# A change to a kernel

A Trainium2 kernel in raw Bass. Each change is traced through the code before it is run; then its result is given, and at the end why.

## The inputs

From the reference program:

~~~python
kernel_name = 'mk_vit_tower_d1_tok_img768_r4_afa6cb'
~~~

The reference program's inputs, by name, type and shape:

~~~text
x: float32 [8, 3, 128, 128]
L0_tok_ln_gamma: float32 [3840]
L0_tok_ln_beta: float32 [3840]
L0_tok_w: float32 [3840, 192]
L0_tok_b: float32 [192]
L0_attn_qkv_w: float32 [576, 192]
L0_attn_qkv_b: float32 [576]
L0_attn_out_w: float32 [192, 192]
L0_attn_out_b: float32 [192]
L0_ffn_router_w: float32 [8, 192]
L0_ffn_w1: float32 [8, 192, 768]
L0_ffn_b1: float32 [8, 768]
L0_ffn_w2: float32 [8, 768, 192]
L0_ffn_b2: float32 [8, 192]
~~~

## The kernel

This version passes the check below. Parts that the changes do not touch are left out, as marked.

~~~python
from contextlib import ExitStack
import concourse.bass as bass
from concourse import mybir
F32 = mybir.dt.float32
F32R = mybir.dt.float32r
U32 = mybir.dt.uint32
ALU = mybir.AluOpType
ACT = mybir.ActivationFunctionType
AX_X = mybir.AxisListType.X
P = 128
PATCH = 16
LN_EPS = 1e-5
HEADS = 12
STRIDE = 8
NEG = -1e30
def vit_tower(nc, x, tok_gamma, tok_beta, tok_w, tok_b, qkv_w, qkv_b, out_w, out_b,
              router_w, w1, b1, w2, b2, out):
    B, C, IMG, _ = x.shape
    D = tok_w.shape[1]
    E, _, F = w1.shape
    GRID = IMG // PATCH
    S = GRID * GRID
    T = B * S
    TT = T // P
    HD = D // HEADS
    NK = S // STRIDE
    SHIFTS = 5
    FEAT = SHIFTS * C * PATCH * PATCH
    QR = PATCH // 2
    REM = D - P
    FC = F // P
    SPAN = 3 * D + D + E
    OUT0, ROUT0 = 3 * D, 4 * D
    WROWS = 96
    HALO = 112
    NX = 8
    LMH = 2 * D + 2
    HIGH0 = D + 2
    STAGE = 2 * F + FC * D
    assert (D, HD, S, T, E, F) == (192, 16, 64, 512, 8, 768)
    with ExitStack() as ctx:
        def sb(name, shape, dt=F32):
            return ctx.enter_context(nc.sbuf_tensor(name, shape, dt))
        def sem(name):
            return ctx.enter_context(nc.semaphore(name))
        ps = ctx.enter_context(nc.psum_tensor("ps", [P, 8, 512], F32))
        BAND0 = 160
        band = sb("band", [P, 432])
# ... lines 49 to 51 left out
        ones_f = sb("ones_f", [P, P])
        ones_r = sb("ones_r", [P, P], F32R)
# ... lines 54 to 67 left out
        halo_g = early[:, C * QR * IMG:].rearrange("p (k w r) -> p k w r", k=2, w=GRID)
        gb_nat = sb("gb_nat", [P, 2, 3, SHIFTS * C])
        gb = sb("gb", [P, 2, SHIFTS, 3 * C])
        gb_halo = sb("gb_halo", [P, 2, 2])
        shifted = sb("shifted", [P, SHIFTS * 2 * C * D])
        wsh = shifted[:, :].rearrange("p (s h n) -> p s h n", s=SHIFTS, h=2)
        merge = sb("merge", [P, (2 * C + 4) * D])
        w_sum = merge[:, 0:2 * C * D].rearrange("p (h c n) -> p h c n", h=2, c=C)
        w_halo = merge[:, 2 * C * D:(2 * C + 2) * D].rearrange("p (k n) -> p k n", k=2)
        wm_halo = merge[:, (2 * C + 2) * D:].rearrange("p (k n) -> p k n", k=2)
        big_r = sb("big_r", [P, 2 * NX * T], F32R)
        xh = big_r[:, 0:NX * T].rearrange("p (k t) -> p k t", k=NX)
        xl = big_r[:, NX * T:].rearrange("p (k t) -> p k t", k=NX)
        sq = sb("sq", [P, 3, 2, T])
        halo = sb("halo", [P, 4 * T])
        x_halo = halo[:, 0:2 * T].rearrange("p (k t) -> p k t", k=2)
        sq_halo = halo[:, 2 * T:].rearrange("p (k t) -> p k t", k=2)
        W1H, W1L, W1R, W2S = 0, F, 2 * F, 3 * F
        wsplit = [sb(f"wsplit{i}", [P, 3 * F + FC * 2 * D], F32R) for i in range(2)]
        wlmh = wsplit[1][:, 0:NX * LMH].rearrange("p (k n) -> p k n", k=NX)
        stage0 = sb("stage0", [P, STAGE])
        staged = [stage0[:, :], early[:, 0:STAGE]]
        mcol = sb("mcol", [P, 2, 2])
        u_part = sb("u_part", [P, D])
        u_sum = sb("u_sum", [P, D])
        bias_row = sb("bias_row", [P, D])
        tokb_row = sb("tokb_row", [P, D])
# ... lines 95 to 101 stand in the diff
        t_b, hb, acc = (raw[:, n * TT * D:(n + 1) * TT * D].rearrange("p (t d) -> p t d", t=TT) for n in range(3))
        wat = sb("wat", [P, 3, SPAN], F32R)
        b1raw = sb("b1raw", [E * FC, P])
        b1t = sb("b1t", [P, E * FC])
        b2sb = sb("b2sb", [E, D])
        bqk = sb("bqk", [P, 4])
        bn = sb("bn", [P, 2, TT, 6])
        mv = sb("mv", [P, 2, TT, 2])
# ... lines 110 to 113 left out
        tiles = [a.rearrange("p (w q x) -> p w q x", w=GRID, q=QR)
# ... lines 115 to 142 left out
        lg = sb("lg", [P, TT, E])
        ex = sb("ex", [P, TT, E])
        top = sb("top", [P, TT, 8])
        topi = sb("topi", [P, TT, 8], U32)
        topf = sb("topf", [P, TT, 8])
        oh = sb("oh", [P, 2, TT, E])
        gs = sb("gs", [P, 2, TT])
# ... lines 150 to 156 stand in the diff
        c_halo0, c_gath0, c_pool, c_band, c_shiftm, c_ones, c_mask = (
            sem(n) for n in ("c_halo0", "c_gath0", "c_pool", "c_band", "c_shiftm", "c_ones", "c_mask"))
        s_gbps, s_gb, s_m, s_gather = sem("s_gbps"), sem("s_gb"), sem("s_m"), sem("s_gather")
        s_xt, s_xhi, s_xlo, s_xsq, s_sqsum = (sem(n) for n in ("s_xt", "s_xhi", "s_xlo", "s_xsq", "s_sqsum"))
        s_ht, s_hcopy, s_hedge, s_hhi, s_hlo, s_hsq = (
            sem(n) for n in ("s_ht", "s_hcopy", "s_hedge", "s_hhi", "s_hlo", "s_hsq"))
        s_merge, s_whi, s_wlo = sem("s_merge"), sem("s_whi"), sem("s_wlo")
        s_watps, s_wathi, s_watlo = sem("s_watps"), sem("s_wathi"), sem("s_watlo")
        s_beta, s_emb, s_sumsq = sem("s_beta"), sem("s_emb"), sem("s_sumsq")
        s_stat, s_pow, s_u, s_urow = sem("s_stat"), sem("s_pow"), sem("s_u"), sem("s_urow")
        s_t1, s_t2, s_h = sem("s_t1"), sem("s_t2"), sem("s_h")
        s_bn, s_mv, s_ve, s_rs, s_n = (sem(n) for n in ("s_bn", "s_mv", "s_ve", "s_rs", "s_n"))
        s_hb, s_tile, s_vs, s_vssb = sem("s_hb"), sem("s_tile"), sem("s_vs"), sem("s_vssb")
        s_nt, s_nhi, s_nlo = sem("s_nt"), sem("s_nhi"), sem("s_nlo")
# ... lines 171 to 173 left out
        s_kb, s_prod, s_near, s_sps, s_sc, s_mx, s_sub, s_exp = (
            sem(n) for n in ("s_kb", "s_prod", "s_near", "s_sps", "s_sc", "s_mx", "s_sub", "s_exp"))
        s_rden, s_ptps, s_pt, s_pv, s_pvn, s_o = (
            sem(n) for n in ("s_rden", "s_ptps", "s_pt", "s_pv", "s_pvn", "s_o"))
        s_ao = sem("s_ao")
        s_at, s_ahi, s_alo, s_op, s_h2 = (sem(n) for n in ("s_at", "s_ahi", "s_alo", "s_op", "s_h2"))
        s_n2t, s_n2hi, s_n2lo = sem("s_n2t"), sem("s_n2hi"), sem("s_n2lo")
        s_rt, s_gmax, s_gsub, s_gexp, s_gtop, s_gidx, s_goh, s_gden, s_gate = (
            sem(n) for n in ("s_rt", "s_gmax", "s_gsub", "s_gexp", "s_gtop", "s_gidx", "s_goh", "s_gden", "s_gate"))
        s_gtps, s_gt, s_b2, s_acc0 = sem("s_gtps"), sem("s_gt"), sem("s_b2"), sem("s_acc0")
        s_mm1, s_gelu, s_ghi, s_glo, s_mm2 = (sem(n) for n in ("s_mm1", "s_gelu", "s_ghi", "s_glo", "s_mm2"))
        s_w1hi, s_w2hi, s_w1lo, s_w2lo = (sem(n) for n in ("s_w1hi", "s_w2hi", "s_w1lo", "s_w2lo"))
        s_acc = sem("s_acc")
        s_evl, s_w1m, s_dve = sem("s_evl"), sem("s_w1m"), sem("s_dve")
# ... lines 188 to 195 stand in the diff
        WGROUPS = [(0, 0, 4, 0), (1, 0, 4, 0), (0, 4, 4, 384), (1, 4, 4, 384)]
        XGROUPS = 2 * C
        def gather_halo(eng, k):
            px = img.rearrange("p c q (w x) -> p w c q x", x=PATCH)
            g = nc.gpsimd if k == 0 else nc.vector
            q_edge = QR - 1 if k == 0 else 0
            g.tensor_copy(halo_g[:, k, 1:GRID, 0:3 * QR].rearrange("p w (c q) -> p w c q", c=C),
                          px[:, 0:GRID - 1, :, :, PATCH - 1]).then_inc(s_gather, 1)
            g.tensor_copy(halo_g[:, k, 0:GRID - 1, 3 * QR:6 * QR].rearrange("p w (c q) -> p w c q", c=C),
                          px[:, 1:GRID, :, :, 0]).then_inc(s_gather, 1)
            g.tensor_copy(halo_g[:, k, :, 64:HALO].rearrange("p w (c x) -> p w c x", c=C),
# ... lines 207 to 210 left out
        def split_low(pool, e, slot):
# ... lines 212 to 216 left out
            nc.gpsimd.tensor_tensor(ws[REM:P, W1R:W1R + F], st[REM:P, F:2 * F],
                                    ws[REM:P, W1R:W1R + F].bitcast(F32), ALU.subtract).then_inc(s_w1lo, 1)
# ... lines 219 to 221 left out
            nc.gpsimd.tensor_tensor(w2v[:, :, 0:D], st[:, 2 * F:].rearrange("p (c n) -> p c n", c=FC),
                                    w2v[:, :, D:].bitcast(F32), ALU.subtract).then_inc(s_w2lo, 1)
        def copy(o, a):
            return nc.scalar.activation(o, a, ACT.Copy)
        def split_high_w1(slot):
            st, ws = staged[slot], wsplit[slot]
            copy(ws[:, W1H:W1H + F], st[:, 0:F]).then_inc(s_w1hi, 1)
            copy(ws[:, W1R:W1R + F], st[:, F:2 * F]).then_inc(s_w1hi, 1)
        def split_high_w2(slot):
# ... lines 231 to 263 stand in the diff
            for n, (a, b) in enumerate(order):
# ... lines 265 to 272 stand in the diff
            sp.dma_start(st[:, 0:F], w1e[:, 0:P, :].rearrange("o p f -> (o p) f")).then_inc(d_stage[slot], 16)
            for half in range(2):
                sp.dma_start(st[half * REM:half * REM + REM, F:2 * F],
                             w1e[:, P:D, :].rearrange("o p f -> (o p) f")).then_inc(d_stage[slot], 16)
# ... lines 277 to 288 stand in the diff
            for b in range(B):
# ... lines 290 to 311 stand in the diff
            load_expert(sp, 1, 1)
            with sp.Fori(1, E // 2) as i:
                for slot in range(2):
                    sp.wait_ge(s_w1lo, i * 2 + slot - 1)
                    sp.wait_ge(s_w2lo, i * 2 + slot - 1)
                    load_expert(sp, i * 2 + slot, slot)
            for t in range(TT):
                sp.wait_ge(s_acc, E * TT + t + 1)
                sp.dma_start(out[t * 2:t * 2 + 2].rearrange("b s d -> (b s) d"),
                             acc[:, t]).then_inc(d_out, 16)
# ... lines 322 to 330 stand in the diff
                step[0] += 1
                ins.then_inc(c_pool, 1)
                pool.wait_ge(c_pool, step[0])
            then(nc.gpsimd.memset(band[:], 0.0))
            then(nc.gpsimd.affine_select(out=band[:], in_=band[:], compare_op=ALU.not_equal, fill=1.0,
                                         base=BAND0, pattern=[[-1, 432]], channel_multiplier=1))
            nc.gpsimd.tensor_copy(from_right[:], band[:, BAND0 + 1:BAND0 + 1 + P]).then_inc(c_band, 1)
            then(nc.gpsimd.tensor_copy(from_left[:], band[:, BAND0 - 1:BAND0 - 1 + P]))
            pool.wait_ge(c_band, 1)
            nc.gpsimd.memset(from_right[:, :].rearrange("p (q x) -> p q x", x=PATCH)[:, :, PATCH - 1:PATCH],
# ... lines 341 to 346 stand in the diff
            nc.gpsimd.memset(ones_f[:], 1.0).then_inc(c_ones, 1)
            nc.gpsimd.memset(neg_half[:], -0.5).then_inc(c_ones, 1)
            nc.gpsimd.memset(nt[:, :, 0:NT0].bitcast(F32), 0.0).then_inc(c_ones, 1)
            for tile, n, w in ((head_of_row, 8, HD),):
                then(nc.gpsimd.memset(tile[:], 1.0))
                then(nc.gpsimd.affine_select(out=tile[:], in_=tile[:], compare_op=ALU.is_ge, fill=0.0,
                                             base=0, pattern=[[-w, n]], channel_multiplier=1))
                then(nc.gpsimd.affine_select(out=tile[:], in_=tile[:], compare_op=ALU.is_ge, fill=0.0,
                                             base=w - 1, pattern=[[w, n]], channel_multiplier=-1))
            then(nc.gpsimd.memset(head_of_key[:], 0.0))
            for j in range(NK):
                then(nc.gpsimd.affine_select(out=head_of_key[:], in_=head_of_key[:], compare_op=ALU.not_equal,
                                             fill=1.0, base=-HEADS * j, pattern=[[-1, HEADS]],
                                             channel_multiplier=1))
            then(nc.gpsimd.memset(key_rep[:], 0.0))
            then(nc.gpsimd.affine_select(out=key_rep[:], in_=key_rep[:], compare_op=ALU.not_equal, fill=1.0,
                                         base=0, pattern=[[-NK, B], [-1, NK], [0, HEADS]],
                                         channel_multiplier=1))
            then(nc.gpsimd.memset(group[:], 1.0))
            then(nc.gpsimd.affine_select(out=group[:], in_=group[:], compare_op=ALU.is_ge, fill=0.0,
                                         base=0, pattern=[[-8, 16]], channel_multiplier=1))
            then(nc.gpsimd.affine_select(out=group[:], in_=group[:], compare_op=ALU.is_ge, fill=0.0,
                                         base=7, pattern=[[8, 16]], channel_multiplier=-1))
# ... lines 370 to 376 left out
            then(nc.gpsimd.affine_select(out=near[:], in_=near[:], compare_op=ALU.not_equal, fill=NEG,
                                         base=0, pattern=[[-1, 2], [-8, 16]], channel_multiplier=1))
            then(nc.gpsimd.affine_select(out=near[:, 1], in_=near[:, 1], compare_op=ALU.not_equal, fill=NEG,
                                         base=0, pattern=[[-S, 16]], channel_multiplier=1))
            for e in range(E):
                nc.gpsimd.memset(iota_e[:, e:e + 1], float(e)).then_inc(c_mask, 1)
            for c in range(1, C):
                pool.wait_ge(s_xsq, 2 * c + 2)
                for half in range(2):
                    if c > 1:
                        pool.wait_ge(s_sqsum, 2 * (c - 2) + half + 1)
                    nc.gpsimd.tensor_tensor(sq[:, 0, half], sq[:, 0, half], sq[:, c, half],
                                            ALU.add).then_inc(s_sqsum, 1)
            pool.wait_ge(s_hsq, 1)
            nc.gpsimd.tensor_tensor(sq_halo[0:HALO, 0], sq_halo[0:HALO, 0], sq_halo[0:HALO, 1],
                                    ALU.add).then_inc(s_sqsum, 1)
            pool.wait_ge(c_ones, 4)
            pool.wait_ge(s_stat, 1)
            nc.gpsimd.tensor_tensor(st4[:, 5], st4[:, 4], neg_half[:], ALU.pow).then_inc(s_pow, 1)
            for t in range(TT):
                pool.wait_ge(s_ve, t + 1)
                nc.gpsimd.tensor_tensor(rs[:, 0, t:t + 1], ve[:, 0, t:t + 1], neg_half[:, 0:1],
                                        ALU.pow).then_inc(s_rs, 1)
            split_low(pool, 0, 0)
            pool.wait_ge(d_rows, 16 * 3)
            pool.wait_ge(s_h, TT)
            nc.gpsimd.tensor_tensor(hb[:], h[:], outb_row[:, :].unsqueeze(1).broadcast_to([P, TT, D]),
                                    ALU.add).then_inc(s_hb, 1)
            for t in range(TT):
                pool.wait_ge(s_ve, TT + t + 1)
                nc.gpsimd.tensor_tensor(rs[:, 1, t:t + 1], ve[:, 1, t:t + 1], neg_half[:, 0:1],
                                        ALU.pow).then_inc(s_rs, 1)
            split_low(pool, 1, 1)
            with pool.Fori(1, E // 2) as i:
                for slot in range(2):
                    split_low(pool, i * 2 + slot, slot)
        @block.scalar
        def _(act):
            gv = tok_gamma.rearrange("(h p k) -> p h k", h=2, k=SHIFTS * C)
# ... lines 416 to 422 stand in the diff
                c, wh = g // 2, g % 2
                act.wait_ge(s_xt, g + 1)
                src = ps[:, XB[g], :].rearrange("p (w r k) -> p k r w", w=4, k=2)
                for out_t, s_done in ((xh, s_xhi), (sq, s_xsq)):
                    if out_t is xh:
                        dst = xh[:, c:2 * C:C, :]
                    else:
                        dst = sq[:, c]
                    dst = dst.rearrange("p k (r w) -> p k r w", w=GRID)[:, :, :, 4 * wh:4 * wh + 4]
                    nc.scalar.activation(dst, src, ACT.Copy if out_t is xh else ACT.Square).then_inc(s_done, 1)
            for k in range(2):
                for wh in range(2):
                    act.wait_ge(s_ht, 2 * k + wh + 1)
                    src = ps[:, HB[2 * k + wh], :].rearrange("p (w b y h) -> p h b y w", w=4, b=B, h=2)
                    dst = x_halo[:, k].rearrange("p (b y w) -> p b y w", b=B, y=GRID)[:, :, :, 4 * wh:4 * wh + 4]
                    copy(dst[0:64], src[0:64, k]).then_inc(s_hcopy, 1)
                    to, of = ((1, 0), (0, 1))[k]
                    rows = GRID - 1
                    copy(dst[64:HALO, :, to:to + rows], src[64:HALO, 1 - k, :, of:of + rows]).then_inc(s_hcopy, 1)
            act.wait_ge(s_hcopy, 8)
# ... lines 443 to 464 stand in the diff
                act.wait_ge(ps_ready, 2)
# ... lines 466 to 471 stand in the diff
                                 bias=bqk[0:REM, 1:2]).then_inc(s_qtsb, 1)
            act.wait_ge(s_qt, 3)
            nc.scalar.activation(kts[:, 0], ps[:, 3, 0:S], ACT.Identity, bias=bqk[:, 2:3]).then_inc(s_qtsb, 1)
            nc.scalar.activation(kts[0:REM, 1], ps[0:REM, 3, S:2 * S], ACT.Identity,
                                 bias=bqk[0:REM, 3:4]).then_inc(s_qtsb, 1)
            act.wait_ge(s_vs, 1)
            copy(v_s[:], ps[0:S, 4, 0:D]).then_inc(s_vssb, 1)
            for t in range(TT):
                b0 = 3 * (t % 2)
                act.wait_ge(s_tok, t + 1)
                copy(kv[:, t, 0], ps[:, b0, 0:2 * D]).then_inc(s_kvsb, 1)
                copy(kv[:, t, 1], ps[:, b0 + 1, 0:2 * D]).then_inc(s_kvsb, 1)
                copy(qtok[:, t], ps[:, b0 + 2, 0:D]).then_inc(s_kvsb, 1)
# ... lines 485 to 521 left out
        def _(pe):
# ... lines 523 to 526 left out
            def shift(n):
                return band[:, BAND0 + n:BAND0 + n + P]
            for half in range(2):
                for s in range(SHIFTS):
                    dst = ps[:, 0, (half * SHIFTS + s) * 9:(half * SHIFTS + s) * 9 + 9]
                    mats = [[(half, ident)], [(half, from_right[:])], [(half, from_left[:])],
                            [(half, shift(PATCH))], [(half, shift(-PATCH))]][s]
                    if s == 3 and half == 0:
                        mats = mats + [(1, shift(PATCH - P))]
                    if s == 4 and half == 1:
                        mats = mats + [(0, shift(P - PATCH))]
# ... lines 538 to 543 stand in the diff
                c, wh = g // 2, g % 2
                for w in range(4):
                    wx = 4 * wh + w
                    mm = nc.tensor.transpose(ps[:, XB[g], w * P:(w + 1) * P],
                                             tiles[c][:, wx].rearrange("p q x -> p (q x)"), ident)
                mm.then_inc(s_xt, 1)
            pe.wait_ge(s_gather, 2 * GATHERS)
            for n in range(4):
                k, wh = n // 2, n % 2
                pe.wait_ge(s_xsq, n + 1)
                pe.wait_ge(s_xlo, n + 1)
# ... lines 555 to 569 stand in the diff
                if r0:
                    mm = nc.tensor.transpose(ps[:, WB[n], 384:384 + E], wraw[0:E, 8, rem * P:(rem + 1) * P],
                                             ident[0:E, 0:E])
# ... lines 573 to 624 stand in the diff
                        if r == 0:
                            pe.wait_ge(ready, count(t))
                        mm = nc.tensor.transpose(ps[:, banks[r], t * P:(t + 1) * P], src[:, t, r * P:(r + 1) * P],
                                                 ident)
                    mm.then_inc(done, 1)
            pe.wait_ge(s_watlo, 4)
            pe.wait_ge(s_wathi, 5)
            pe.wait_ge(s_stat, 1)
            transposes(n1, s_n, lambda t: 2 * t + 2, (5, 6), s_nt)
            def nx(cols):
                return lambda a: nt[:, a, cols]
            def wx_(cols):
                return lambda b: wat[:, b, cols]
            every = slice(NT0, NT0 + T)
# ... lines 639 to 739 left out
            for t in range(TT):
                mm = nc.tensor.transpose(ps[0:E, AB[0], t * P:(t + 1) * P], gates[:, t], ident)
            mm.then_inc(s_gtps, 1)
            pe.wait_ge(s_gt, 1)
            for t in range(TT):
                nc.tensor.matmul(ps[:, AB[t], 0:D], gt[:, t], b2sb[:], start=True, stop=True).then_inc(s_b2, 1)
            def steps(i, last):
                for j in range(2 * FC):
                    if j + LAG < 2 * FC:
                        layer1(i, j + LAG)
                    elif not last:
                        layer1(i + 1, j + LAG - 2 * FC)
                    layer2(i, j)
            with pe.Fori(0, E // 2 - 1) as i:
                steps(i, False)
            steps(E // 2 - 1, True)
        @block.vector
# ... lines 757 to 766 stand in the diff
            nc.vector.tensor_copy(wlmh[:, 0:2 * C, D:D + 2].rearrange("p (h c) k -> p h c k", h=2),
                                  mcol[:, :, :].unsqueeze(2).broadcast_to([P, 2, C, 2])).then_inc(s_m, 1)
            dve.wait_ge(c_ones, 4)
            nc.vector.tensor_copy(wlmh[0:HALO, 2 * C:NX, D:D + 2],
                                  ones_f[0:HALO, 0:4].rearrange("p (k n) -> p k n", k=2)).then_inc(s_m, 1)
            nc.vector.tensor_copy(ones_r[:], ones_f[:]).then_inc(s_m, 1)
            dve.wait_ge(d_img, 16 * B)
            dve.wait_ge(c_gath0, 1)
            retile(nc.vector.tensor_copy, 0)
            gather_halo(dve, 1)
            halo_rows = x_halo[64:HALO].rearrange("p k (b y w) -> p k b y w", b=B, y=GRID)
            nc.vector.memset(halo_rows[:, 0, :, 0], 0.0).then_inc(s_hedge, 1)
            nc.vector.memset(halo_rows[:, 1, :, GRID - 1], 0.0).then_inc(s_hedge, 1)
            for g in range(XGROUPS):
                c, wh = g // 2, g % 2
                dve.wait_ge(s_xt, g + 1)
                dve.wait_ge(s_xhi, g + 1)
                dve.wait_ge(s_xsq, g + 1)
                src = ps[:, XB[g], :].rearrange("p (w r k) -> p k r w", w=4, k=2)
                def part(tensor):
                    return tensor[:, c:2 * C:C, :].rearrange("p k (r w) -> p k r w", w=GRID)[
                        :, :, :, 4 * wh:4 * wh + 4]
                tt(part(xl), src, part(xh).bitcast(F32), ALU.subtract).then_inc(s_xlo, 1)
# ... lines 790 to 804 stand in the diff
                        gam = gb[:, half, s, c:c + 1]
                        if s == 0:
                            ins = nc.vector.tensor_scalar(dst, src, gam, None, ALU.mult)
                        else:
                            dve.wait_ge(s_merge, half * C * SHIFTS + (s - 1) * C + c + 1)
                            ins = nc.vector.scalar_tensor_tensor(out=dst, in0=src, scalar=gam, in1=dst,
# ... lines 811 to 819 stand in the diff
                tt(wlmh[:, ch, 0:D], w_sum[:, half], wlmh[:, ch, HIGH0:].bitcast(F32),
                   ALU.subtract).then_inc(s_wlo, 1)
            dve.wait_ge(s_whi, 3)
            ch = slice(2 * C, NX)
            tt(wlmh[0:HALO, ch, 0:D], wm_halo[0:HALO], wlmh[0:HALO, ch, HIGH0:].bitcast(F32),
               ALU.subtract).then_inc(s_wlo, 1)
            n_chain = [0]
            def link(ins):
                n_chain[0] += 1
                ins.then_inc(s_dve, 1)
                dve.wait_ge(s_dve, n_chain[0])
            dve.wait_ge(s_beta, 1)
            dve.wait_ge(d_rows, 16 * 3)
            tt(bias_row[:], ps[:, BETAB, 0:D], tokb_row[:], ALU.add).then_inc(s_urow, 1)
            dve.wait_ge(s_emb, 2)
            link(nc.vector.tensor_scalar(st4[:, 0].unsqueeze(2), ps[:, EMB0:EMB0 + TT, D:D + 1], -1.0 / FEAT, None,
                                         ALU.mult))
# ... lines 837 to 843 stand in the diff
            dve.wait_ge(s_urow, 2)
            for t in range(TT):
                nc.vector.scalar_tensor_tensor(out=t_a[:, t], in0=u_sum[:], scalar=st4[:, 0, t:t + 1],
                                               in1=ps[:, EMB0 + t, HIGH0:LMH], op0=ALU.mult,
                                               op1=ALU.add).then_inc(s_t1, 1)
            for t in range(TT):
                dve.wait_ge(s_t1, t + 1)
                tt(t_b[:, t], t_a[:, t], ps[:, EMB0 + t, 0:D], ALU.add).then_inc(s_t2, 1)
            dve.wait_ge(s_pow, 1)
            for t in range(TT):
# ... lines 854 to 859 stand in the diff
                    dve.wait_ge(ready, t + 1)
                    nc.vector.bn_stats(bn[:, which, t], src[:, t]).then_inc(s_bn, 1)
                for t in range(TT):
                    dve.wait_ge(s_bn, base + t + 1)
                    nc.vector.bn_aggr(mv[:, which, t], bn[:, which, t]).then_inc(s_mv, 1)
                for t in range(TT):
                    dve.wait_ge(s_mv, base + t + 1)
                    nc.vector.tensor_scalar(ve[:, which, t:t + 1], mv[:, which, t, 1:2], LN_EPS, None,
                                            ALU.add).then_inc(s_ve, 1)
                for t in range(TT):
                    dve.wait_ge(s_rs, base + t + 1)
                    for o, a, n in ((0, 0, D), (D, P, REM)):
                        nc.vector.tensor_scalar(dst[:, t, o:o + n], src[:, t, a:a + n], mv[:, which, t, 0:1],
# ... lines 873 to 1016 left out
~~~

## The check

Each version is built for the chip and then run in the instruction-level simulator with its race detector on. The run must end, and the outputs must be finite and agree with the reference within bounds. A version can fail by a data race, a semaphore race, a deadlock, NaN or inf, wrong values, a read of memory that it has not written, or a refusal by the build. The simulator fills memory that was never written with NaN and refuses most reads of bytes that still belong to an earlier tile.

## Change 1, to the kernel above

~~~diff
--- before.py
+++ after.py
@@ -95,7 +95,10 @@
         qkvb_row = sb("qkvb_row", [P, 3 * D])
         outb_row = sb("outb_row", [P, D])
         st4 = sb("st4", [P, 6, TT])
-        h = sb("h", [P, TT, D])
+        h_raw = sb("h", [P, TT * D])
+        h = h_raw[:, :].rearrange("p (t d) -> p t d", t=TT)
+        PICK0, PICKW = HALO - QR, 2 * HALO - QR
+        pick_left, pick_right, pick_last = (h_raw[:, n * PICKW:(n + 1) * PICKW] for n in range(3))
         t_a = sb("t_a", [P, TT, D])
         raw = sb("raw", [P, 9 * 2 * P])
         wraw = raw[0:WROWS, :].rearrange("p (n d) -> p n d", n=9)
@@ -150,7 +153,8 @@
         gates = sb("gates", [P, TT, E])
         gt = halo[0:E, 0:T].rearrange("e (t p) -> e t p", t=TT)
         d_img, d_gb, d_halo_w = sem("d_img"), sem("d_gb"), sem("d_halo_w")
-        d_wsh = [sem("d_wsh0"), sem("d_wsh1")]
+        d_wsh = [[sem(f"d_wsh{half}_{s}") for s in range(SHIFTS)] for half in range(2)]
+        d_bqk, c_edge, c_pick, s_wdup = sem("d_bqk"), sem("c_edge"), sem("c_pick"), sem("s_wdup")
         d_rows, d_small = sem("d_rows"), sem("d_small")
         d_stage = [sem("d_stage0"), sem("d_stage1")]
         d_out = sem("d_out")
@@ -188,8 +192,10 @@
         block = ctx.enter_context(nc.Block())
         XB = [1, 2, 3, 4, 5, 6]
         HB = [1, 2, 3, 4]
-        WB = [5, 6, 0, 5]
-        EMB0, SQB, UB, BETAB = 1, 6, 0, 7
+        WB = [5, 6, 5, 6]
+        EMB0, SQB, UB, BETAB = 1, 7, 0, 7
+        SQ0 = 256
+        GBH0 = 96
         LAG = 3
         HPB = [0, 1, 2, 3]
         AB = [4, 5, 6, 7]
@@ -231,33 +237,21 @@
             st, ws = staged[slot], wsplit[slot]
             copy(ws[:, W2S:].rearrange("p (c n) -> p c n", c=FC)[:, :, D:],
                  st[:, 2 * F:].rearrange("p (c n) -> p c n", c=FC)).then_inc(s_w2hi, 1)
-        def small_dmas(act):
+        def small_dmas(sp):
             def every(ap):
                 return ap.unsqueeze(0).broadcast_to([P, ap.shape[0]])
-            act.wait_ge(c_halo0, 2)
-            for gi, vec in enumerate((tok_gamma, tok_beta)):
-                v = vec.rearrange("(y x s c) -> y x s c", y=PATCH, x=PATCH, s=SHIFTS)
-                for k in range(2):
-                    for r0, n, src in halo_rows_of(v, k):
-                        act.dma_start(gb_halo[r0:r0 + n, gi, k:k + 1], src.unsqueeze(1),
-                                      allow_slow_non_contiguous=True).then_inc(d_halo_w, 16)
-            wv = qkv_w.rearrange("(n p) d -> p n d", p=WROWS)
-            ov = out_w.rearrange("(n p) d -> p n d", p=WROWS)
-            for dst, src in ((wraw[:, 0:6], wv), (wraw[:, 6:8], ov)):
-                act.dma_start(dst[:, :, 0:D], src).then_inc(d_small, 16)
-                act.dma_start(dst[:, :, D:], src[:, :, P:D]).then_inc(d_small, 16)
-            act.dma_start(wraw[0:E, 8, 0:D], router_w).then_inc(d_small, 16)
-            act.dma_start(wraw[0:E, 8, D:], router_w[:, P:D]).then_inc(d_small, 16)
-            act.dma_start(b1raw[:], b1.rearrange("e (c p) -> (e c) p", p=P)).then_inc(d_small, 16)
-            act.dma_start(b2sb[:], b2).then_inc(d_small, 16)
+            sp.dma_start(wraw[:, 0:6, 0:D], qkv_w.rearrange("(n p) d -> p n d", p=WROWS)).then_inc(d_small, 16)
+            sp.dma_start(wraw[:, 6:8, 0:D], out_w.rearrange("(n p) d -> p n d", p=WROWS)).then_inc(d_small, 16)
+            sp.dma_start(wraw[0:E, 8, 0:D], router_w).then_inc(d_small, 16)
+            sp.dma_start(b1raw[:], b1.rearrange("e (c p) -> (e c) p", p=P)).then_inc(d_small, 16)
+            sp.dma_start(tokb_row[:], every(tok_b)).then_inc(d_rows, 16)
+            sp.dma_start(qkvb_row[:], every(qkv_b)).then_inc(d_rows, 16)
+            sp.dma_start(outb_row[:], every(out_b)).then_inc(d_rows, 16)
             for n, (o, m) in enumerate(((0, P), (P, REM), (D, P), (D + P, REM))):
-                act.dma_start(bqk[0:m, n:n + 1], qkv_b[o:o + m].unsqueeze(1),
-                              allow_slow_non_contiguous=True).then_inc(d_small, 16)
-            act.dma_start(tokb_row[:], every(tok_b)).then_inc(d_rows, 16)
-            act.dma_start(qkvb_row[:], every(qkv_b)).then_inc(d_rows, 16)
-            act.dma_start(outb_row[:], every(out_b)).then_inc(d_rows, 16)
-        SMALL_DMAS = 12
-        GB_HALO_DMAS = 2 * 2 * 3 * C
+                sp.dma_start(bqk[0:m, n:n + 1], qkv_b[o:o + m].unsqueeze(1),
+                             allow_slow_non_contiguous=True).then_inc(d_bqk, 16)
+            sp.dma_start(b2sb[:], b2).then_inc(d_bqk, 16)
+        SMALL_DMAS, BQK_DMAS = 4, 5
         def triple(dst, x_of, w_of, x_stationary):
             order = ((0, 0), (0, 1), (1, 0), (2, 2), (3, 2)) if x_stationary else \
                 ((0, 0), (1, 0), (0, 1), (2, 2), (3, 2))
@@ -265,8 +259,7 @@
                 lhs, rhs = (x_of(a), w_of(b)) if x_stationary else (w_of(b), x_of(a))
                 mm = nc.tensor.matmul(dst, lhs, rhs, start=(n == 0), stop=(n == 4))
             return mm
-        WSH_DMAS = [7, 7]
-        HALO_W_DMAS = 2 * 3 * C
+        HALO_W_DMAS = 3 * C
         def load_expert(sp, e, slot):
             st = staged[slot]
             w1e, w2e = w1[bass.ds(e, 1)], w2[bass.ds(e, 1)]
@@ -277,12 +270,6 @@
             sp.dma_start(st[:, 2 * F:].rearrange("p (c n) -> p c n", c=FC),
                          w2e.rearrange("o (c p) n -> (o p) c n", p=P)).then_inc(d_stage[slot], 16)
         STAGE_DMAS = 4
-        def halo_rows_of(v, k):
-            y, s = ((0, 3), (PATCH - 1, 4))[k]
-            for c in range(C):
-                yield QR * c, QR, v[k * QR:(k + 1) * QR, 0, 1, c]
-                yield 3 * QR + QR * c, QR, v[k * QR:(k + 1) * QR, PATCH - 1, 2, c]
-                yield 64 + PATCH * c, PATCH, v[y, :, s, c]
         @block.sync
         def _(sp):
             wv = tok_w.rearrange("(p k) e -> p (k e)", k=SHIFTS * C)
@@ -290,22 +277,23 @@
                 sp.dma_start(img[b * 2 * GRID:(b + 1) * 2 * GRID],
                              x[b].rearrange("c (r q) w -> r c q w", q=QR)).then_inc(d_img, 16)
             OFF = [0, 1, -1, PATCH, -PATCH]
+            sp.wait_ge(c_edge, 4)
             for half in range(2):
                 for s in range(SHIFTS):
                     lo = half * P + OFF[s]
                     first, last = max(0, lo), min(2 * P, lo + P)
-                    a, z = first - lo, last - lo
-                    cols = slice(s * C * D, (s + 1) * C * D)
-                    sp.dma_start(wsh[a:z, s, half], wv[first:last, cols]).then_inc(d_wsh[half], 16)
-                    if a > 0:
-                        sp.dma_start(wsh[0:a, s, half], wv[0:a, cols]).then_inc(d_wsh[half], 16)
-                    if z < P:
-                        sp.dma_start(wsh[z:P, s, half], wv[0:P - z, cols]).then_inc(d_wsh[half], 16)
-            sp.wait_ge(c_halo0, 2)
-            pv = tok_w.rearrange("(y x s c) e -> y x s c e", y=PATCH, x=PATCH, s=SHIFTS)
-            for k in range(2):
-                for r0, n, src in halo_rows_of(pv, k):
-                    sp.dma_start(w_halo[r0:r0 + n, k], src).then_inc(d_halo_w, 16)
+                    sp.dma_start(wsh[first - lo:last - lo, s, half],
+                                 wv[first:last, s * C * D:(s + 1) * C * D]).then_inc(d_wsh[half][s], 16)
+            sp.wait_ge(c_halo0, 1)
+            pv = tok_w.rearrange("(k y x s c) e -> y x s c k e", k=2, x=PATCH, s=SHIFTS, c=C)
+            last_row = ((PATCH - 1) * PATCH * SHIFTS + 1) * C
+            for c in range(C):
+                sp.dma_start(w_halo[QR * c:QR * (c + 1)], pv[:, 0, 1, c]).then_inc(d_halo_w, 16)
+                sp.dma_start(w_halo[QR * (C + c):QR * (C + c + 1)], pv[:, PATCH - 1, 2, c]).then_inc(d_halo_w, 16)
+                above_below = bass.AP(tensor=tok_w.tensor, offset=(3 * C + c) * D,
+                                      ap=[[SHIFTS * C * D, PATCH], [last_row * D, 2], [1, D]])
+                sp.dma_start(w_halo[64 + PATCH * c:64 + PATCH * (c + 1)], above_below).then_inc(d_halo_w, 16)
+            small_dmas(sp)
             sp.wait_ge(s_xt, XGROUPS)
             load_expert(sp, 0, 0)
             sp.wait_ge(s_ht, 4)
@@ -322,9 +310,6 @@
             sp.wait_ge(d_out, 16 * TT)
         @block.gpsimd
         def _(pool):
-            nc.gpsimd.memset(w_halo[:], 0.0).then_inc(c_halo0, 1)
-            nc.gpsimd.memset(gb_halo[:], 0.0).then_inc(c_halo0, 1)
-            nc.gpsimd.memset(halo_g, 0.0).then_inc(c_gath0, 1)
             nc.gpsimd.memset(gb_nat[:, :, 2, :], 1.0).then_inc(c_ones, 1)
             step = [0]
             def then(ins):
@@ -341,6 +326,14 @@
                              0.0).then_inc(c_shiftm, 1)
             nc.gpsimd.memset(from_left[:, :].rearrange("p (q x) -> p q x", x=PATCH)[:, :, 0:1],
                              0.0).then_inc(c_shiftm, 1)
+            then(nc.gpsimd.memset(h_raw[:, 0:3 * PICKW], 0.0))
+            for pick, base, per in ((pick_left, PICK0 * PATCH, PATCH),
+                                    (pick_right, PICK0 * PATCH - (PATCH - 1), PATCH),
+                                    (pick_last, PICK0 - (P - PATCH), 1)):
+                nc.gpsimd.affine_select(out=pick, in_=pick, compare_op=ALU.not_equal, fill=1.0, base=base,
+                                        pattern=[[-per, PICKW]], channel_multiplier=1).then_inc(c_pick, 1)
+            nc.gpsimd.memset(halo_g, 0.0).then_inc(c_gath0, 1)
+            pool.wait_ge(c_gath0, 1)
             pool.wait_ge(d_img, 16 * B)
             retile(nc.gpsimd.tensor_copy, 2)
             gather_halo(pool, 0)
@@ -416,7 +409,6 @@
             bv = tok_beta.rearrange("(h p k) -> p h k", h=2, k=SHIFTS * C)
             act.dma_start(gb_nat[:, :, 0, :], gv).then_inc(d_gb, 16)
             act.dma_start(gb_nat[:, :, 1, :], bv).then_inc(d_gb, 16)
-            small_dmas(act)
             act.wait_ge(d_img, 16 * B)
             retile(copy, 1)
             for g in range(XGROUPS):
@@ -443,22 +435,25 @@
             act.wait_ge(s_hedge, 2)
             copy(xh[0:HALO, 2 * C:NX], x_halo[0:HALO]).then_inc(s_hhi, 1)
             nc.scalar.activation(sq_halo[0:HALO], x_halo[0:HALO], ACT.Square).then_inc(s_hsq, 1)
+            for half in range(2):
+                act.wait_ge(s_merge, C * SHIFTS * (half + 1))
+                copy(wlmh[:, half * C:half * C + C, HIGH0:], w_sum[:, half]).then_inc(s_whi, 1)
+            act.wait_ge(s_merge, 2 * C * SHIFTS + 2)
+            copy(wlmh[0:HALO, 2 * C:NX, HIGH0:], wm_halo[0:HALO]).then_inc(s_whi, 1)
+            act.wait_ge(d_small, 16 * SMALL_DMAS)
+            copy(wraw[:, 0:8, D:], wraw[:, 0:8, P:D]).then_inc(s_wdup, 1)
+            copy(wraw[0:E, 8, D:], wraw[0:E, 8, P:D]).then_inc(s_wdup, 1)
+            act.wait_ge(s_emb, 2)
+            copy(u_part[:], ps[:, UB, 0:D]).then_inc(s_u, 1)
             for n, (rem, _, _, col) in enumerate(WGROUPS):
                 act.wait_ge(s_watps, n + 1)
                 width = 384 if col == 0 else SPAN - 384
                 copy(wat[:, 2 if rem else 0, col:col + width], ps[:, WB[n], 0:width]).then_inc(s_wathi, 1)
                 if n == 3:
                     copy(b1t[:], ps[:, WB[n], 400:400 + E * FC]).then_inc(s_wathi, 1)
-            for half in range(2):
-                act.wait_ge(s_merge, C * SHIFTS * (half + 1))
-                copy(wlmh[:, half * C:half * C + C, HIGH0:], w_sum[:, half]).then_inc(s_whi, 1)
-            act.wait_ge(s_merge, 2 * C * SHIFTS + 2)
-            copy(wlmh[0:HALO, 2 * C:NX, HIGH0:], wm_halo[0:HALO]).then_inc(s_whi, 1)
             act.wait_ge(d_stage[0], 16 * STAGE_DMAS)
             split_high_w1(0)
             split_high_w2(0)
-            act.wait_ge(s_emb, 2)
-            copy(u_part[:], ps[:, UB, 0:D]).then_inc(s_u, 1)
             def high_parts(ps_ready, banks, dst, done):
                 act.wait_ge(ps_ready, 1)
                 copy(dst[:, 0], ps[:, banks[0], :]).then_inc(done, 1)
@@ -466,6 +461,7 @@
                 copy(dst[:, 2], ps[:, banks[1], :]).then_inc(done, 1)
             high_parts(s_nt, (5, 6), nt[:, :, NT0:], s_nhi)
             act.wait_ge(s_qt, 1)
+            act.wait_ge(d_bqk, 16 * BQK_DMAS)
             nc.scalar.activation(qt[:, 0], ps[:, 1, :], ACT.Identity, bias=bqk[:, 0:1]).then_inc(s_qtsb, 1)
             act.wait_ge(s_qt, 2)
             nc.scalar.activation(qt[0:REM, 1], ps[0:REM, 2, :], ACT.Identity,
@@ -538,6 +534,24 @@
                     for n, (src, m) in enumerate(mats):
                         mm = nc.tensor.matmul(dst, m, gb_nat[:, src, :, s * C:(s + 1) * C],
                                               start=(n == 0), stop=(n == len(mats) - 1))
+            pe.wait_ge(c_pick, 3)
+            for k in range(2):
+                dst = ps[0:HALO, 0, GBH0 + 2 * k:GBH0 + 2 * k + 2]
+                for c in range(C):
+                    left = PICK0 - QR * c
+                    right = left - C * QR
+                    nc.tensor.matmul(dst, pick_left[:, left:left + HALO], gb_nat[:, k, 0:2, C + c],
+                                     start=(c == 0), stop=False)
+                    nc.tensor.matmul(dst, pick_right[:, right:right + HALO], gb_nat[:, k, 0:2, 2 * C + c],
+                                     start=False, stop=False)
+                    if k == 0:
+                        above = BAND0 - 64 - PATCH * c
+                        mm = nc.tensor.matmul(dst, band[0:PATCH, above:above + HALO], gb_nat[0:PATCH, 0, 0:2, 3 * C + c],
+                                              start=False, stop=(c == C - 1))
+                    else:
+                        below = PICK0 - 64 - PATCH * c
+                        mm = nc.tensor.matmul(dst, pick_last[:, below:below + HALO], gb_nat[:, 1, 0:2, 4 * C + c],
+                                              start=False, stop=(c == C - 1))
             mm.then_inc(s_gbps, 1)
             pe.wait_ge(s_tile, C)
             for g in range(XGROUPS):
@@ -555,15 +569,60 @@
                 for w in range(4):
                     mm = nc.tensor.transpose(ps[0:HALO, HB[n], w * P:(w + 1) * P], halo_g[:, k, 4 * wh + w, :], ident)
                 mm.then_inc(s_ht, 1)
-            pe.wait_ge(d_small, 16 * SMALL_DMAS)
+            def beta_times(half):
+                for s in range(SHIFTS):
+                    pe.wait_ge(d_wsh[half][s], 16)
+                    for c in range(C):
+                        nc.tensor.matmul(ps[:, BETAB, 0:D],
+                                         gb[:, half, s, C + c:C + c + 1].broadcast_to([P, P]),
+                                         wsh[:, s, half, c * D:(c + 1) * D],
+                                         start=(half + s + c == 0), stop=False)
+            def embed(chunks):
+                for ch in chunks:
+                    if ch % C == 0:
+                        pe.wait_ge(s_wlo, ch // C + 1)
+                    K = P if ch < 2 * C else HALO
+                    for t in range(TT):
+                        tok = slice(t * P, (t + 1) * P)
+                        nc.tensor.matmul(ps[:, EMB0 + t, 0:LMH], xh[0:K, ch, tok], wlmh[0:K, ch, :],
+                                         start=(ch == 0), stop=False)
+                        mm = nc.tensor.matmul(ps[:, EMB0 + t, D:LMH], xl[0:K, ch, tok], wlmh[0:K, ch, D:],
+                                              start=False, stop=(ch == NX - 1))
+                    if ch == NX - 1:
+                        mm.then_inc(s_emb, 1)
+                    mm = nc.tensor.matmul(ps[:, UB, 0:LMH], ones_r[0:K, :], wlmh[0:K, ch, :],
+                                          start=(ch == 0), stop=(ch == NX - 1))
+                return mm
+            pe.wait_ge(s_gb, 2)
+            beta_times(0)
+            pe.wait_ge(s_hcopy, 8)
+            pe.wait_ge(s_xlo, XGROUPS)
+            pe.wait_ge(s_xhi, XGROUPS)
+            pe.wait_ge(s_m, 4)
+            embed(range(C))
+            beta_times(1)
+            pe.wait_ge(d_halo_w, 16 * HALO_W_DMAS)
+            for k in range(2):
+                mm = nc.tensor.matmul(ps[:, BETAB, 0:D], gb_halo[0:HALO, k, 1:2].broadcast_to([HALO, P]),
+                                      w_halo[0:HALO, k], start=False, stop=(k == 1))
+            mm.then_inc(s_beta, 1)
+            pe.wait_ge(s_sqsum, 5)
+            for t in range(TT):
+                tok = slice(t * P, (t + 1) * P)
+                for n in range(3):
+                    lhs = sq[:, 0, n, tok] if n < 2 else sq_halo[0:HALO, 0, tok]
+                    rhs = mcol[:, n, :] if n < 2 else ones_f[0:HALO, 0:2]
+                    mm = nc.tensor.matmul(ps[:, SQB, SQ0 + 2 * t:SQ0 + 2 * t + 2], lhs, rhs,
+                                          start=(n == 0), stop=(n == 2))
+            mm.then_inc(s_sumsq, 1)
+            embed(range(C, 2 * C))
+            pe.wait_ge(s_hhi, 1)
+            pe.wait_ge(s_hlo, 1)
+            embed(range(2 * C, NX)).then_inc(s_emb, 1)
+            pe.wait_ge(s_wdup, 2)
             for n, (rem, r0, nr, _) in enumerate(WGROUPS):
-                if n < 2:
-                    pe.wait_ge(s_xsq, 5 + n)
-                    pe.wait_ge(s_xlo, 5 + n)
-                if n == 2:
-                    pe.wait_ge(s_gb, 1)
-                if n == 3:
-                    pe.wait_ge(s_watlo, 1)
+                if n >= 2:
+                    pe.wait_ge(s_watlo, n - 1)
                 for r in range(nr):
                     mm = nc.tensor.transpose(ps[:, WB[n], r * WROWS:(r + 1) * WROWS],
                                              wraw[:, r0 + r, rem * P:(rem + 1) * P], ident[0:WROWS, 0:WROWS])
@@ -573,52 +632,6 @@
                 if n == 3:
                     mm = nc.tensor.transpose(ps[:, WB[n], 400:400 + E * FC], b1raw[:], ident[0:E * FC, 0:E * FC])
                 mm.then_inc(s_watps, 1)
-            pe.wait_ge(s_gb, 1)
-            for half in range(2):
-                pe.wait_ge(d_wsh[half], 16 * WSH_DMAS[half])
-                for s in range(SHIFTS):
-                    for c in range(C):
-                        nc.tensor.matmul(ps[:, BETAB, 0:D],
-                                         gb[:, half, s, C + c:C + c + 1].broadcast_to([P, P]),
-                                         wsh[:, s, half, c * D:(c + 1) * D],
-                                         start=(half + s + c == 0), stop=False)
-            pe.wait_ge(d_halo_w, 16 * (HALO_W_DMAS + GB_HALO_DMAS))
-            for k in range(2):
-                mm = nc.tensor.matmul(ps[:, BETAB, 0:D], gb_halo[0:HALO, 1, k:k + 1].broadcast_to([HALO, P]),
-                                      w_halo[0:HALO, k], start=False, stop=(k == 1))
-            mm.then_inc(s_beta, 1)
-            pe.wait_ge(s_hcopy, 8)
-            pe.wait_ge(s_xlo, XGROUPS)
-            pe.wait_ge(s_xhi, XGROUPS)
-            pe.wait_ge(s_wathi, 3)
-            pe.wait_ge(s_watlo, 3)
-            pe.wait_ge(s_m, 4)
-            for ch in range(NX):
-                if ch % C == 0:
-                    pe.wait_ge(s_wlo, ch // C + 1)
-                if ch == 2 * C:
-                    pe.wait_ge(s_hhi, 1)
-                    pe.wait_ge(s_hlo, 1)
-                K = P if ch < 2 * C else HALO
-                for t in range(TT):
-                    tok = slice(t * P, (t + 1) * P)
-                    nc.tensor.matmul(ps[:, EMB0 + t, 0:LMH], xh[0:K, ch, tok], wlmh[0:K, ch, :],
-                                     start=(ch == 0), stop=False)
-                    mm = nc.tensor.matmul(ps[:, EMB0 + t, D:LMH], xl[0:K, ch, tok], wlmh[0:K, ch, D:],
-                                          start=False, stop=(ch == NX - 1))
-                if ch == NX - 1:
-                    mm.then_inc(s_emb, 1)
-                mm = nc.tensor.matmul(ps[:, UB, 0:LMH], ones_r[0:K, :], wlmh[0:K, ch, :],
-                                      start=(ch == 0), stop=(ch == NX - 1))
-            mm.then_inc(s_emb, 1)
-            pe.wait_ge(s_sqsum, 5)
-            for t in range(TT):
-                tok = slice(t * P, (t + 1) * P)
-                for n in range(3):
-                    lhs = sq[:, 0, n, tok] if n < 2 else sq_halo[0:HALO, 0, tok]
-                    rhs = mcol[:, n, :] if n < 2 else ones_f[0:HALO, 0:2]
-                    mm = nc.tensor.matmul(ps[:, SQB, 2 * t:2 * t + 2], lhs, rhs, start=(n == 0), stop=(n == 2))
-            mm.then_inc(s_sumsq, 1)
             def transposes(src, ready, count, banks, done):
                 for r in range(2):
                     for t in range(TT):
@@ -757,10 +770,15 @@
         def _(dve):
             def tt(o, a, b, op):
                 return nc.vector.tensor_tensor(o, a, b, op)
+            for edge in (wsh[0:32, 2, 0], wsh[0:32, 4, 0], wsh[96:P, 1, 1], wsh[96:P, 3, 1]):
+                nc.vector.memset(edge, 0.0).then_inc(c_edge, 1)
+            nc.vector.memset(w_halo[:], 0.0).then_inc(c_halo0, 1)
             dve.wait_ge(s_gbps, 1)
+            nc.vector.tensor_copy(gb_halo[0:HALO].rearrange("p k g -> p (k g)"),
+                                  ps[0:HALO, 0, GBH0:GBH0 + 4]).then_inc(s_gb, 1)
             nc.vector.tensor_copy(gb[:, :, :, :].rearrange("p h s k -> p (h s k)"),
                                   ps[:, 0, 0:2 * SHIFTS * 9]).then_inc(s_gb, 1)
-            dve.wait_ge(s_gb, 1)
+            dve.wait_ge(s_gb, 2)
             nc.vector.tensor_reduce(mcol[:], gb[:, :, :, 6:8].rearrange("p h s k -> p h k s"), AX_X,
                                     ALU.add).then_inc(s_m, 1)
             dve.wait_ge(s_m, 1)
@@ -790,15 +808,9 @@
             dve.wait_ge(s_hhi, 1)
             tt(xl[0:HALO, 2 * C:NX], x_halo[0:HALO], xh[0:HALO, 2 * C:NX].bitcast(F32),
                ALU.subtract).then_inc(s_hlo, 1)
-            for n, (rem, _, _, col) in enumerate(WGROUPS):
-                width = 384 if col == 0 else SPAN - 384
-                dve.wait_ge(s_wathi, n + 1 + (n == 3))
-                rows = slice(REM, P) if rem else slice(0, P)
-                tt(wat[rows, 2 if rem else 1, col:col + width], ps[rows, WB[n], 0:width],
-                   wat[rows, 2 if rem else 0, col:col + width].bitcast(F32), ALU.subtract).then_inc(s_watlo, 1)
             for half in range(2):
-                dve.wait_ge(d_wsh[half], 16 * WSH_DMAS[half])
                 for s in range(SHIFTS):
+                    dve.wait_ge(d_wsh[half][s], 16)
                     for c in range(C):
                         src = wsh[:, s, half, c * D:(c + 1) * D]
                         dst = w_sum[:, half, c]
@@ -811,9 +823,9 @@
                                                                  op0=ALU.mult, op1=ALU.add)
                         ins.then_inc(s_merge, 1)
                 if half == 1:
-                    dve.wait_ge(d_halo_w, 16 * (HALO_W_DMAS + GB_HALO_DMAS))
+                    dve.wait_ge(d_halo_w, 16 * HALO_W_DMAS)
                     for k in range(2):
-                        nc.vector.tensor_scalar(wm_halo[0:HALO, k], w_halo[0:HALO, k], gb_halo[0:HALO, 0, k:k + 1],
+                        nc.vector.tensor_scalar(wm_halo[0:HALO, k], w_halo[0:HALO, k], gb_halo[0:HALO, k, 0:1],
                                                 None, ALU.mult).then_inc(s_merge, 1)
                 dve.wait_ge(s_whi, half + 1)
                 ch = slice(half * C, half * C + C)
@@ -837,7 +849,7 @@
             dve.wait_ge(s_u, 1)
             tt(u_sum[:], ps[:, UB, HIGH0:LMH], u_part[:], ALU.add).then_inc(s_urow, 1)
             dve.wait_ge(s_sumsq, 1)
-            link(nc.vector.tensor_scalar(st4[:, 1], ps[:, SQB, 0:2 * TT:2], 1.0 / FEAT, None, ALU.mult))
+            link(nc.vector.tensor_scalar(st4[:, 1], ps[:, SQB, SQ0:SQ0 + 2 * TT:2], 1.0 / FEAT, None, ALU.mult))
             link(tt(st4[:, 2], st4[:, 0], st4[:, 0], ALU.mult))
             link(tt(st4[:, 3], st4[:, 1], st4[:, 2], ALU.subtract))
             nc.vector.tensor_scalar(st4[:, 4], st4[:, 3], LN_EPS, None, ALU.add).then_inc(s_stat, 1)
@@ -854,6 +866,12 @@
                 dve.wait_ge(s_t2, t + 1)
                 nc.vector.scalar_tensor_tensor(out=h[:, t], in0=t_b[:, t], scalar=st4[:, 5, t:t + 1],
                                                in1=bias_row[:], op0=ALU.mult, op1=ALU.add).then_inc(s_h, 1)
+            for n, (rem, _, _, col) in enumerate(WGROUPS):
+                width = 384 if col == 0 else SPAN - 384
+                dve.wait_ge(s_wathi, n + 1 + (n == 3))
+                rows = slice(REM, P) if rem else slice(0, P)
+                tt(wat[rows, 2 if rem else 1, col:col + width], ps[rows, WB[n], 0:width],
+                   wat[rows, 2 if rem else 0, col:col + width].bitcast(F32), ALU.subtract).then_inc(s_watlo, 1)
             def layer_norm(which, src, ready, dst):
                 base = which * TT
                 for t in range(TT):
~~~

### Trace

1. Inventory, in diff order.
- `h` becomes a view of `h_raw` [128, 768], with `pick_left/right/last` of 216 columns each on top.
- `d_wsh` becomes one semaphore per half and shift. `d_bqk`, `c_edge`, `c_pick`, `s_wdup` are new.
- `WB` becomes [5,6,5,6], `SQB` 7, with `SQ0` 256 and `GBH0` 96.
- `small_dmas` moves to the sync queue, and the duplicate columns `wraw[..., D:]` move to an ACT copy.
- Halo weight loads shrink to 9. The edges of `wsh` are zeroed instead of loaded.
- The gpsimd memsets of the halo tiles move, and the picks are built.
- ACT moves the `wat` copies behind `u_part`.
- PE builds `gb_halo` in bank 0, splits the beta and embed loops, and puts the WGROUPS transposes last.
- DVE copies `gb_halo` and moves the `wat` low parts behind `h`.

2. Picks against `h`. D=192 and TT=4 give 768 columns; 3*216 = 648 fits. PE reads the picks before `s_gbps`. DVE writes `h` only after `s_emb` 2, which PE posts later in its program order. The overlay is ordered.

3. Pick contents. `pick_left` holds 1 where p = 16(j-104). With slice start 104-8c, column m takes q = m-8c, p = 16q, so only q 0..7 exist. `pick_right` gives q = m-24-8c, p = 16q+15, equally bounded. `band[0:PATCH, above:...]` is bounded by its 16 partitions.

`pick_last` has base 104-112 = -8, so it holds 1 where p = j+8. For c=0 the slice starts at 40, and column m takes p = 48+m. Column 64 gives p 112 as meant. Does column 0 give nothing? It gives p 48, a legal partition, and all 128 partitions are contracted. Columns 0..63 therefore receive gamma and beta of partitions 48..111 of shift 4. Starts 24 and 8 leak too. No printed line clears those ones, so `gb_halo` for k=1 holds false values on rows 0..47. That is a value fault unless something is met earlier.

4. `wsh` edges. half 0, s=2: lo=-1, row 0 missing, zeroed by `wsh[0:32,2,0]`. s=4: rows 0..15 missing, zeroed by the same range. half 1, s=1: row 127 missing; s=3: rows 112..127, covered by 96..127. `c_edge` 4 precedes all loads. `w_halo` is zeroed before the loads by `c_halo0` 1, and its 9 loads match `HALO_W_DMAS` = 3*C.

5. Bank 0. Each `gb` group finishes before the next starts, so clearing bits does no harm. DVE reads columns 96..99 and 0..89 after `s_gbps`. PE starts UB in bank 0 only after `pe.wait_ge(s_gb, 2)`. Ordered.

6. Embed banks 1..4. `s_hcopy` 8 and `s_xlo`/`s_xhi` 6 finish their readers. Since DVE waits on `s_xsq` before each `xl`, the squares are done too. Ordered.

7. Bank 7 now holds beta (columns 0..191) and the square sums (256..263). PE posts `s_beta`, then writes the square sums once `s_sqsum` is 5. DVE reads `ps[:, BETAB, 0:D]` after `s_beta` and `d_rows`. Is there an edge between that read and the writes? DVE waits on `s_emb` and `s_sumsq` only afterwards, and before it writes the square sums PE waits on nothing DVE posts after the read. The bytes differ, yet the Trainium skill's PSUM page says a TensorE write and a VectorE read on the same bank and quadrant collide even on disjoint columns. No semaphore excludes it, though timing may separate them.

8. Wait cycles. PE embed 0 needs `s_wlo` 1, from DVE merge and ACT `s_whi` 1. ACT no longer waits for `s_watps` before `s_whi`, so that closes. ACT then waits for `s_emb` 2, copies `u_part`, and copies the `wat` groups. PE group 2 needs `s_watlo` 1, which DVE gives after `h`. `h` needs `s_u`, `s_sumsq`, `s_stat` and the Pool `s_pow`, none of which needs group 2. For n=3 DVE wants `s_wathi` 5, and ACT posts 4+1. No cycle.

9. `small_dmas` counts: `d_small` 4, `d_rows` 3, `d_bqk` 4+1 = 5. All match. The ACT copy takes 64 columns (128:192) into 192:256, as wide as the old DMA.

10. `raw`. `raw` is [128, 2304]. `wraw` is its first 96 partitions as nine blocks of 256. `t_b, hb, acc` are columns 0..767, 768..1535 and 1536..2303 of the same bytes. Previously PE did every WGROUPS transpose before it posted `s_emb`, and DVE waited on `s_emb` 2 before `t_b`.

Now the last embed posts `s_emb` 2, and only then come `pe.wait_ge(s_wdup, 2)` and group 0 with r0=0, nr=4. Its transposes read `wraw` blocks 0..3, columns 0..1023. Group 1 reads the same blocks.

11. What holds DVE away from columns 0..767 meanwhile? Its path is `s_emb` 2, the `st4` link, `s_u` 1 (ACT, right after `s_emb` 2), `s_sumsq` (posted earlier by PE), `s_urow`, `t_a`, then `tt(t_b[:, t], ...)` for t=0, columns 0..191. None is posted by a WGROUPS transpose. DVE's first wait depending on `s_watps` is `s_wathi` 1, after all four `h` writes. PE has no wait on `s_t2` for groups 0 and 1. So the `t_b` writes and the PE reads have no edge in either direction.

12. Groups 2 and 3. They read blocks 4..7, columns 1024..2047, plus block 8 for the router. Gpsimd writes `hb`, columns 768..1535, after `pool.wait_ge(s_h, TT)`. Group 2 starts after `s_watlo` 1, which DVE posts after `s_h` 4. Pool waits on no `s_watps`. `split_low(pool, 0, 0)` runs before, with partly unseen waits on the expert's stage; `split_high_w1(0)` on ACT now stands after the `wat` copies, and if `split_low` waits on it, that would order `hb`. Those lines are left out, so this second overlap stays open. Step 11 does not depend on them.

13. Weighing. The unordered pair of step 11 exists on every schedule as a missing edge: DVE writing `t_b` over `wraw` blocks that PE groups 0 and 1 still read. Step 7 adds a bank conflict of the same class. Step 3 gives wrong values, which would show only in the comparison after a completed run. A race detector meets the missing edge first, so the forecast is a data race, with wrong values as the alternative.

Verdict before the run: it fails with a data race (chance of passing: 2 in 100).

### Result

The version failed with a data race.

~~~text
PsumBankConflict: PSUM bank conflict (core 0): DVE READ(ps) and the earlier PE WRITE(ps) both use PSUM bank 7, partitions 0-31, and nothing orders them: the earlier instruction is PE instruction #140 and engine DVE is only synchronized with PE instructions through #129.
Prior Instruction I-853 :  PE Matmult out=[dt.float32@ps_set+3846:[[4096, 128], [1, 2]]] in=[dt.float32@mcol_set+2:[[4, 128], [1, 2]], dt.float32@sq_set+896:[[3072, 128], [1, 128]]] start_tensor_calc=False stop_tensor_calc=False tile_size=(128, 128) tile_position=(0, 0) 
Current Instruction I-1722 : DVE TensorTensor wait:S[d_rows]>=48 out=[dt.float32@bias_row_set:[[192, 128], [1, 192]]] in=[dt.float32@ps_set+3584:[[4096, 128], [1, 192]], dt.float32@tokb_row_set:[[192, 128], [1, 192]]] op=AluOpType.add  update:S[s_urow]++1
~~~

## Trying a fix

Step 7: PE #140 writes `SQB` bank 7 unordered against DVE's `bias_row` read; DVE is synchronized through #129. The square sums can follow `s_urow` 1, safely after the last embed. Steps 3, 11 and 12 get bounded `pick_last` and `s_watps` waits before `t_b` and `hb`.

~~~diff
--- before.py
+++ after.py
@@ -328,9 +328,9 @@
                              0.0).then_inc(c_shiftm, 1)
             then(nc.gpsimd.memset(h_raw[:, 0:3 * PICKW], 0.0))
-            for pick, base, per in ((pick_left, PICK0 * PATCH, PATCH),
-                                    (pick_right, PICK0 * PATCH - (PATCH - 1), PATCH),
-                                    (pick_last, PICK0 - (P - PATCH), 1)):
+            for pick, base, per, width in ((pick_left, PICK0 * PATCH, PATCH, PICKW),
+                                           (pick_right, PICK0 * PATCH - (PATCH - 1), PATCH, PICKW),
+                                           (pick_last[:, PICK0:PICKW], PATCH - P, 1, PICKW - PICK0)):
                 nc.gpsimd.affine_select(out=pick, in_=pick, compare_op=ALU.not_equal, fill=1.0, base=base,
-                                        pattern=[[-per, PICKW]], channel_multiplier=1).then_inc(c_pick, 1)
+                                        pattern=[[-per, width]], channel_multiplier=1).then_inc(c_pick, 1)
             nc.gpsimd.memset(halo_g, 0.0).then_inc(c_gath0, 1)
             pool.wait_ge(c_gath0, 1)
@@ -394,4 +394,5 @@
             pool.wait_ge(d_rows, 16 * 3)
             pool.wait_ge(s_h, TT)
+            pool.wait_ge(s_watps, 4)
             nc.gpsimd.tensor_tensor(hb[:], h[:], outb_row[:, :].unsqueeze(1).broadcast_to([P, TT, D]),
                                     ALU.add).then_inc(s_hb, 1)
@@ -607,5 +608,10 @@
                                       w_halo[0:HALO, k], start=False, stop=(k == 1))
             mm.then_inc(s_beta, 1)
+            embed(range(C, 2 * C))
+            pe.wait_ge(s_hhi, 1)
+            pe.wait_ge(s_hlo, 1)
+            embed(range(2 * C, NX)).then_inc(s_emb, 1)
             pe.wait_ge(s_sqsum, 5)
+            pe.wait_ge(s_urow, 1)
             for t in range(TT):
                 tok = slice(t * P, (t + 1) * P)
@@ -616,8 +622,4 @@
                                           start=(n == 0), stop=(n == 2))
             mm.then_inc(s_sumsq, 1)
-            embed(range(C, 2 * C))
-            pe.wait_ge(s_hhi, 1)
-            pe.wait_ge(s_hlo, 1)
-            embed(range(2 * C, NX)).then_inc(s_emb, 1)
             pe.wait_ge(s_wdup, 2)
             for n, (rem, r0, nr, _) in enumerate(WGROUPS):
@@ -859,4 +861,5 @@
                                                in1=ps[:, EMB0 + t, HIGH0:LMH], op0=ALU.mult,
                                                op1=ALU.add).then_inc(s_t1, 1)
+            dve.wait_ge(s_watps, 2)
             for t in range(TT):
                 dve.wait_ge(s_t1, t + 1)
~~~

`s_urow` 1 is posted after DVE's beta read, which needs only `s_beta` and earlier work, so PE cannot close a cycle there. Groups 0 and 1 need no `t_b`, and groups 2 and 3 need no `hb`, so both `s_watps` waits can end. `pick_last` now holds ones only in columns 104 to 119. The new risk is a left-out wait or another aliasing fault; the printed orders weigh for a pass. Chance of passing: 83 in 100.

The patched version passed the check.

The check confirms the patched version as a whole; the hunks were not tested singly, and it was not run on a chip. The patch cures the bank fault but gives up the square sums' place between embed chunks; a DVE wait on `s_sumsq` before the `bias_row` add would keep it. The forecast's "needs only `s_beta` and earlier work" does not name `d_rows`, on which that read also waits. The sync queue issues those loads before it waits on anything from PE, so they close no cycle.

## Why change 1 failed

The deciding rule comes from the PSUM page of the Trainium skill and from the message: two engines on one bank and quadrant need an order even when their columns are disjoint. Before the change the square sums used bank 6, so the read of bank 7 needed only `s_beta`. The page measured hardware errors and wrong reads for such overlap, so a chip would be harmed whenever the two coincide; whether they do here was not run.

The trace in hindsight. Step 7 found the reported pair, but step 13 ranked another first. False: step 13, "A race detector meets the missing edge first", meaning step 11's; the check reported bank 7. Too narrow: step 3, "on rows 0..47"; the source is p = 48+m-16c, so false values also reach rows 48..63 for every c, rows 64..79 for c=1 and rows 64..95 for c=2. Rows 48..63 do no harm, since `w_halo` is zero there. Step 12 left the `hb` overlap open on left-out lines, and neither run settles it: the patched version has Pool wait for `s_watps` 4 before `hb`. It also bounds `pick_last` and has DVE wait for `s_watps` 2 before `t_b`, so the failures of steps 3 and 11 were never shown by a run.

To carry over. When a change moves a matmul result into a PSUM bank that already holds another result, check that every other engine's read or write of that bank is ordered against all the matmuls into it that share a 32-partition quadrant with that access, before or after, and not merely behind the one producing its own columns.
